# A change to a kernel

A Trainium2 kernel in raw Bass. Each change is traced through the code before it is run; then its result is given, and at the end why.

## The inputs

The reference program's inputs, by name, type and shape:

~~~text
x: float32 [8, 128, 512]
itok_B_1_7: int32 [8]
itok_Bx16_0_63: int32 [8, 16]
itok_B_207_1644: int32 [8]
L0_cond_weight: float32 [512, 512]
L0_cond_bias: float32 [512]
L0_cond_lora_a_weights: float32 [8, 16, 512]
L0_cond_lora_b_weights: float32 [8, 512, 16]
L0_cond_scaling_factors: float32 [8]
L0_attn_w_qkv: float32 [768, 512]
L0_attn_b_qkv: float32 [768]
L0_attn_w_dense: float32 [512, 512]
L0_attn_b_dense: float32 [512]
L0_cond2_Wq: float32 [4096, 512]
L0_cond2_Wk: float32 [1024, 512]
L0_cond2_Wv: float32 [1024, 512]
L0_cond2_Wo: float32 [512, 4096]
L0_cond2_q_norm_w: float32 [128]
L0_cond2_k_norm_w: float32 [128]
L0_cond2_k_cache: float32 [64, 32, 8, 128]
L0_cond2_v_cache: float32 [64, 32, 8, 128]
L0_ffn_W: float32 [512, 512]
L0_ffn_b: float32 [512]
L0_ffn_A: float32 [64, 512]
L0_ffn_B: float32 [512, 64]
L0_ffn_gate_w: float32 [4, 512]
L0_ffn_gate_b: float32 [4]
~~~

## The kernel

This version passes the check below. Parts that the changes do not touch are left out, as marked.

~~~python
from contextlib import ExitStack
import numpy as np
import concourse.bass as bass
from concourse import mybir
ALU = mybir.AluOpType
ACT = mybir.ActivationFunctionType
AX = mybir.AxisListType
F32 = mybir.dt.float32
F32R = mybir.dt.float32r
BF16 = mybir.dt.bfloat16
I32 = mybir.dt.int32
P = 128
B, S, D = 8, 128, 512
KT = D // P
H1, G1, D1 = 32, 8, 16
R1 = 16
C1 = 8
QKV1 = (H1 + 2 * G1) * D1
G, REP, HD = 8, 4, 128
PAGES, PSIZE, NPP = 64, 32, 16
L = PSIZE * NPP
LT = L // P
NT = LT + 1
QKV2 = (REP + 2) * HD
SCALE2 = 1.0 / float(np.sqrt(HD))
EPS = 1e-6
MASKED = -1e30
TWO_PI = (6.28125, 0.0019350051879882812, 3.019916050e-07)
RANKS = (8, 16, 32, 64)
MAXR, NR = 64, 4
W3 = D + NR + MAXR
def wait(eng, sem, value):
    if isinstance(value, int) and value <= 0:
        return
    eng.wait_ge(sem, value)
def hold(eng):
    eng.nop(nofuse=True)
def wide(ap, n):
    return ap.unsqueeze(2).broadcast_to([ap.shape[0], ap.shape[1], n])
def over(ap, n):
    return ap.unsqueeze(1).broadcast_to([ap.shape[0], n, ap.shape[1]])
def phase1(nc, t, x1t_h, x1t_l, ident, consts, raw, raw_in, x1_dram, kv_dram):
    with ExitStack() as ctx:
        sb = lambda n, s, d=F32: ctx.enter_context(nc.sbuf_tensor("a_" + n, s, d))
        sem = lambda n: ctx.enter_context(nc.semaphore("a_" + n))
        ps = ctx.enter_context(nc.psum_tensor("a_ps", [P, 8, 512], F32))
        SC, PT, CTX, M0, M1, M2 = (0, 1), (2, 3), 4, 5, 6, 7
        NQK = H1 + G1
# ... lines 49 to 99 left out
        def slots(eng, slot):
            slot(0)
            with eng.Fori(1, B - 1) as b:
                slot(b)
            slot(B - 1)
        def has_next(b):
            return not (isinstance(b, int) and b == B - 1)
        def has_last(b):
            return not (isinstance(b, int) and b == 0)
        block = ctx.enter_context(nc.Block())
        cond_weights = ((wc, "wc"), (b_cond, "b_cond"))
        qkv_weights = ((wq, "wq"), (b_qkv, "b_qkv"), (cos, "cos"), (sin, "sin"), (ident, "ident"))
        rest = ((blocks, "blocks"), (causal, "causal"), (wd, "wd"), (b_dense, "b_dense"))
        load_tables, table_angles, table_products, table_sines = tables(nc, ctx, t, consts)
        @block.sync
        def _(sp):
            sp.dma_start(adapters[:], t["adapters"]).then_inc(ids_in, 16)
            sp.dma_start(pages[:], t["pages"]).then_inc(ids_in, 16)
            def load(b):
                wait(sp, yt_ps, b)
                wait(sp, low_sb, b)
                sp.dma_start(xt[:], t["xt"][:, :, bass.ds(b, 1), :].rearrange("p k b s -> p k (b s)")).then_inc(xt_in, 16)
                a = sp.value_load(adapters[0:1, bass.ds(b, 1)], min_val=0, max_val=7)
                sp.dma_start(la[:], t["la"][bass.ds(a, 1)].rearrange("a (k p) r -> p (a k) r", p=P)).then_inc(xt_in, 16)
                sp.dma_start(lb[:], t["lb"][bass.ds(a, 1)].rearrange("a r o -> (a r) o")).then_inc(xt_in, 16)
                sp.dma_start(ls[:], t["ls"][bass.ds(a, 1)].rearrange("a r o -> (a r) o")).then_inc(xt_in, 16)
            def load_in(b):
                wait(sp, xb_sb, b)
                sp.dma_start(xin[:], t["x"][bass.ds(b, 1)].rearrange("b s d -> (b s) d")).then_inc(xin_in, 16)
            def store(b):
                sp.wait_ge(x1_sb, b + 1)
                sp.dma_start(x1_dram[bass.ds(b, 1)].rearrange("b s d -> (b s) d"), x1[:]).then_inc(x1_out, 16)
            def gather(b):
                for j in range(NPP):
                    page = sp.value_load(pages[0:1, bass.ds(b * NPP + j, 1)], min_val=0, max_val=PAGES - 1)
                    sp.dma_start(kv_dram[bass.ds(b, 1), :, j * PSIZE:(j + 1) * PSIZE].rearrange("b g s d -> (b g) (s d)"),
                                 t["kv"][bass.ds(page, 1)].rearrange("a g s d -> (a g) (s d)")).then_inc(gathered, 16)
# ... lines 137 to 143 left out
            def slot(b):
                if has_next(b):
                    load(b + 1)
                load_in(b)
                gather(b)
                if has_last(b):
                    store(b - 1)
# ... lines 151 to 155 left out
        def _(pe):
            def low_rank(a):
                pe.wait_ge(xt_in, 64 * (a + 1))
                wait(pe, xl_sb, a - 2)
                for k in range(KT):
                    mm = pe.matmul(ps[0:R1, M0, 0:P], la[:, k], xt[:, k], start=k == 0, stop=k == KT - 1)
                mm.then_inc(low_ps, 1)
# ... lines 163 to 189 left out
            def scores(b, c):
                if c == 0:
                    pe.wait_ge(qt_sb, b + 1)
                if c % 2 == 0:
                    pe.wait_ge(bd_sb, KT * b + c // 2 + 1)
                wait(pe, masked, 8 * b + c - 1)
                pe.matmul(ps[:, SC[c % 2], :], qt[:, c // 2], bd[:, c // 2, 4 * (c % 2):4 * (c % 2) + 4].rearrange("p j s -> p (j s)"),
                          start=True, stop=True).then_inc(sc_ps, 1)
            def turn_probs(b, c):
                pe.wait_ge(exp_done, 8 * b + c + 1)
                n = 4 * b + c // 2
                wait(pe, pt_sb[c % 2], n)
                for j in range(4):
                    mm = pe.transpose(ps[:, PT[c % 2], j * P:(j + 1) * P], pr[:, c % 2, j], ident[:])
                mm.then_inc(pt_ps, 1)
# ... lines 205 to 213 left out
            def turn_context(d):
                pe.wait_ge(cx_sb, d + 1)
                wait(pe, bd_sb, KT * (d + 2 if has_next(d) else d + 1))
                for k in range(KT):
                    mm = pe.transpose(ps[:, M2, k * P:(k + 1) * P], cx[:, k * P:(k + 1) * P], ident[:])
                mm.then_inc(cxt_ps, 1)
            def dense(d):
                pe.wait_ge(cxt_sb, d + 1)
                if has_next(d + 1) and has_next(d):
                    pe.wait_ge(low_sb, d + 3)
                wait(pe, xl_sb, d)
                for k in range(KT):
                    mm = pe.matmul(ps[:, M0, :], cxt[:, k], wd[:, k], start=k == 0, stop=k == KT - 1)
                mm.then_inc(de_ps, 1)
            def turn_x1(d):
                pe.wait_ge(x1_sb, d + 1)
                for k in range(KT):
                    mm = pe.transpose(ps[:, M0, k * P:(k + 1) * P], x1[:, k * P:(k + 1) * P], ident[:])
                mm.then_inc(xt_ps, 1)
            def slot(b):
                nxt, last = has_next(b), has_last(b)
                scores(b, 0)
                if last:
                    context(b - 1, 7)
                if nxt:
                    low_rank(b + 1)
                scores(b, 1)
                if nxt:
                    cond(b + 1)
                if last:
                    turn_context(b - 1)
                turn_probs(b, 0)
                scores(b, 2)
                turn_probs(b, 1)
                scores(b, 3)
                if last:
                    dense(b - 1)
                context(b, 0)
                turn_probs(b, 2)
                context(b, 1)
                scores(b, 4)
                if nxt:
                    project(b + 1)
                turn_probs(b, 3)
                context(b, 2)
                scores(b, 5)
                turn_probs(b, 4)
                context(b, 3)
                if last:
                    turn_x1(b - 1)
                scores(b, 6)
                turn_probs(b, 5)
                context(b, 4)
                scores(b, 7)
                if nxt:
                    turn(b + 1)
                turn_probs(b, 6)
                context(b, 5)
                context(b, 6)
                turn_probs(b, 7)
            low_rank(0)
            pe.wait_ge(cond_in, 16 * len(cond_weights))
            cond(0)
            pe.wait_ge(qkv_in, 16 * len(qkv_weights))
            project(0)
            turn(0)
            pe.wait_ge(rest_in, 16 * len(rest))
            slots(pe, slot)
            context(B - 1, 7)
            turn_context(B - 1)
            dense(B - 1)
            turn_x1(B - 1)
        @block.scalar
        def _(act):
            def low_out(a):
                act.wait_ge(low_ps, a + 1)
                wait(act, yt_ps, a)
                act.activation(low[:], ps[0:R1, M0, 0:P], ACT.Copy, scale=ls[:, 0:1]).then_inc(low_sb, 1)
            def y_out(a):
                act.wait_ge(yt_ps, a + 1)
                wait(act, kv_ps, a)
                for o in range(KT):
                    op = act.activation(yt[:, o], ps[:, M1, o * P:(o + 1) * P], ACT.Identity, bias=b_cond[:, o:o + 1])
                op.then_inc(yt_sb, 1)
            def qt_out(a):
                act.wait_ge(qt_ps, a + 1)
                wait(act, sc_ps, 8 * a)
                act.activation(qt[:].rearrange("p k s -> p (k s)"), ps[:, M1, :], ACT.Copy).then_inc(qt_sb, 1)
            def exponent(b, c):
                act.wait_ge(bias_sb, 8 * b + c + 1)
                wait(act, pt_ps, 8 * b + c - 1)
                for j in range(4):
                    h = 4 * c + j
                    op = act.activation(pr[:, c % 2, j], sm[:, c % 2, j], ACT.Exp, bias=nb[:, h:h + 1],
                                        scale=1.0 / D1, accum_out=rs[:, h:h + 1])
                op.then_inc(exp_done, 1)
            def probs_out(b, c):
                act.wait_ge(pt_ps, 8 * b + c + 1)
                wait(act, pv_done, 8 * b + c - 1)
                act.activation(pt[:, c % 2].rearrange("p j s -> p (j s)"), ps[:, PT[c % 2], :], ACT.Copy).then_inc(pt_sb[1], 1)
            def context_out(d):
                act.wait_ge(cxt_ps, d + 1)
                wait(act, de_ps, d)
                act.activation(cxt[:].rearrange("p k s -> p (k s)"), ps[:, M2, :], ACT.Copy).then_inc(cxt_sb, 1)
            def x1_high(d):
                act.wait_ge(xt_ps, d + 1)
                act.activation(x1t_h[:, bass.ds(d, 1)].rearrange("p b k s -> p (b k s)"), ps[:, M0, :], ACT.Copy).then_inc(xh_sb, 1)
            def slot(b):
                nxt, last = has_next(b), has_last(b)
                exponent(b, 0)
                if nxt:
                    low_out(b + 1)
                exponent(b, 1)
                if nxt:
                    y_out(b + 1)
                if last:
                    context_out(b - 1)
                exponent(b, 2)
                probs_out(b, 1)
                exponent(b, 3)
                exponent(b, 4)
                probs_out(b, 3)
                exponent(b, 5)
                if last:
                    x1_high(b - 1)
                exponent(b, 6)
                probs_out(b, 5)
                if nxt:
                    qt_out(b + 1)
                exponent(b, 7)
                probs_out(b, 7)
            load_tables(act)
            low_out(0)
            act.wait_ge(cond_in, 16 * len(cond_weights))
            y_out(0)
            table_sines(act)
            qt_out(0)
            slots(act, slot)
            context_out(B - 1)
            x1_high(B - 1)
        @block.vector
        def _(dve):
            def qkv_out(a):
                dve.wait_ge(q_ps, a + 1)
                wait(dve, rope_ab, a)
                wait(dve, v_sb, a)
                dve.tensor_tensor(qkv[:, 0:D], ps[:, M2, :], b_qkv[:, 0:D], ALU.add)
                dve.wait_ge(kv_ps, a + 1)
                dve.tensor_tensor(qkv[:, D:], ps[:, M1, 0:QKV1 - D], b_qkv[:, D:], ALU.add).then_inc(qkv_sb, 1)
            def rope_sum(a):
                dve.wait_ge(rope_ab, a + 1)
                wait(dve, kt_ps, a)
                dve.tensor_tensor(qr[:], rope_a[:, 0:H1].rearrange("p h d -> p (h d)"),
                                  rope_b[:, 0:H1].rearrange("p h d -> p (h d)"), ALU.add)
                shape = [P, G1, 4, D1]
                dve.tensor_tensor(kr[:], rope_a[:, H1:].unsqueeze(2).broadcast_to(shape),
                                  rope_b[:, H1:].unsqueeze(2).broadcast_to(shape), ALU.add).then_inc(rope_done, 1)
            def keys_out(a, parts):
                dve.wait_ge(kt_ps, a + 1)
                wait(dve, sc_ps, 8 * a)
                for k in parts:
                    dve.tensor_tensor(bd[:, k], over(ps[:, M2, k * P:(k + 1) * P], 8), wide(blocks[:], P), ALU.mult).then_inc(bd_sb, 1)
            def mask(b, c):
                dve.wait_ge(sc_ps, 8 * b + c + 1)
                wait(dve, exp_done, 8 * b + c - 1)
                hold(dve)
                for j in range(4):
                    h = 4 * c + j
                    op = dve.tensor_tensor_reduce(sm[:, c % 2, j], ps[:, SC[c % 2], j * P:(j + 1) * P], causal[:], 1.0, MASKED,
                                                  ALU.add, ALU.max, mx[:, h:h + 1])
                op.then_inc(masked, 1)
                dve.wait_ge(masked, 8 * b + c + 1)
                dve.tensor_scalar(nb[:, 4 * c:4 * c + 4], mx[:, 4 * c:4 * c + 4], -1.0 / D1, None, ALU.mult).then_inc(bias_sb, 1)
            def probs_out(b, c):
                dve.wait_ge(pt_ps, 8 * b + c + 1)
                wait(dve, pv_done, 8 * b + c - 1)
                dve.tensor_copy(pt[:, c % 2].rearrange("p j s -> p (j s)"), ps[:, PT[c % 2], :]).then_inc(pt_sb[0], 1)
            def invert(b):
                dve.wait_ge(exp_done, 8 * (b + 1))
                wait(dve, cx_sb, b)
                dve.reciprocal(ri[:], rs[:]).then_inc(ri_sb, 1)
            def normalize(b):
                dve.wait_ge(ri_sb, b + 1)
                dve.wait_ge(pv_done, 8 * (b + 1))
                wait(dve, cxt_ps, b)
                dve.tensor_tensor(cx[:].rearrange("p (h d) -> p h d", d=D1), ps[:, CTX, :].rearrange("p (h d) -> p h d", d=D1),
                                  wide(ri[:], D1), ALU.mult).then_inc(cx_sb, 1)
            def residual(d):
                dve.wait_ge(de_ps, d + 1)
                dve.wait_ge(xb_sb, d + 1)
                wait(dve, xt_ps, d)
                wait(dve, x1_out, 16 * d)
                dve.tensor_tensor(x1[:], ps[:, M0, :], xb[:], ALU.add).then_inc(x1_sb, 1)
            def x1_rest(d):
                dve.wait_ge(xh_sb, d + 1)
                dve.tensor_tensor(x1t_l[:, bass.ds(d, 1)].rearrange("p b k s -> p (b k s)"), ps[:, M0, :],
                                  x1t_h[:, bass.ds(d, 1)].rearrange("p b k s -> p (b k s)"), ALU.subtract).then_inc(xl_sb, 1)
            def slot(b):
                nxt, last = has_next(b), has_last(b)
                mask(b, 0)
                if last:
                    normalize(b - 1)
                mask(b, 1)
                probs_out(b, 0)
                mask(b, 2)
                mask(b, 3)
                if last:
                    residual(b - 1)
                probs_out(b, 2)
                mask(b, 4)
                if nxt:
                    qkv_out(b + 1)
                mask(b, 5)
                probs_out(b, 4)
                mask(b, 6)
                if nxt:
                    rope_sum(b + 1)
                mask(b, 7)
                if last:
                    x1_rest(b - 1)
                if nxt:
                    keys_out(b + 1, range(1))
                probs_out(b, 6)
                if nxt:
                    keys_out(b + 1, range(1, KT))
                invert(b)
            table_angles(dve)
            dve.wait_ge(qkv_in, 16 * len(qkv_weights))
            qkv_out(0)
            table_products(dve)
            rope_sum(0)
            dve.wait_ge(rest_in, 16 * len(rest))
            keys_out(0, range(KT))
            slots(dve, slot)
            normalize(B - 1)
            residual(B - 1)
            x1_rest(B - 1)
        @block.gpsimd
        def _(pool):
            def rope(a):
                pool.wait_ge(qkv_sb, a + 1)
                wait(pool, rope_done, a)
                qk = qkv[:, 0:NQK * D1].rearrange("p (h d) -> p h d", d=D1)
                half = D1 // 2
                pool.tensor_tensor(rope_a[:], qk, over(cos[:], NQK), ALU.mult)
                pool.tensor_tensor(rope_b[:, :, 0:half], qk[:, :, half:], over(sin[:, 0:half], NQK), ALU.mult)
                pool.tensor_tensor(rope_b[:, :, half:], qk[:, :, 0:half], over(sin[:, half:], NQK), ALU.mult).then_inc(rope_ab, 1)
            def values(a):
                pool.wait_ge(qkv_sb, a + 1)
                wait(pool, pv_done, 8 * a)
                hold(pool)
                pool.tensor_copy(v[:].rearrange("p g d -> p (g d)"), qkv[:, NQK * D1:]).then_inc(v_sb, 1)
            def with_bias(b):
                pool.wait_ge(xin_in, 16 * (b + 1))
                wait(pool, x1_sb, b)
                pool.tensor_tensor(xb[:], xin[:], b_dense[:], ALU.add).then_inc(xb_sb, 1)
            def slot(b):
                with_bias(b)
                if has_next(b):
                    rope(b + 1)
                    values(b + 1)
            pool.wait_ge(qkv_in, 16 * len(qkv_weights))
            rope(0)
            values(0)
            pool.wait_ge(rest_in, 16 * len(rest))
            slots(pool, slot)
def tables(nc, ctx, t, consts):
    mask_row, mask_col, cw, sw = consts
    sb = lambda n, s, d=F32: ctx.enter_context(nc.sbuf_tensor("t_" + n, s, d))
    sem = lambda n: ctx.enter_context(nc.semaphore("t_" + n))
    lens = sb("lens", [P, B], I32)
    lenf = sb("lenf", [P, B])
    key_row = sb("key_row", [P, L])
    key_col = sb("key_col", [P, LT])
    token = sb("token", [P, 1])
    inv = sb("inv", [P, HD // 2])
    norms = sb("norms", [P, 2, HD])
    pos = sb("pos", [P, B])
    angle = sb("angle", [P, B, HD // 2])
    turns = sb("turns", [P, B, HD // 2])
    sine = sb("sine", [P, B, HD // 2])
    half_sine = sb("half_sine", [P, B, HD // 2])
    minus_sine = sb("minus_sine", [P, B, HD // 2])
# ... lines 497 to 499 left out
    def load_tables(act):
        for dst, name in loads:
            act.dma_start(dst[:], t[name]).then_inc(loaded, 16)
    done = [0]
    def then(dve, op):
        done[0] += 1
        op.then_inc(step, 1)
        dve.wait_ge(step, done[0])
    def table_angles(dve):
        dve.wait_ge(loaded, 16 * len(loads))
        then(dve, dve.tensor_copy(lenf[:], lens[:]))
        then(dve, dve.tensor_scalar(pos[:], lenf[:], token[:, 0:1], None, ALU.add))
        then(dve, dve.tensor_tensor(angle[:], wide(pos[:], HD // 2), over(inv[:], B), ALU.mult))
        then(dve, dve.tensor_scalar(turns[:], angle[:], 1.0 / (2 * np.pi), 12582912.0, ALU.mult, ALU.add))
        then(dve, dve.tensor_scalar(turns[:], turns[:], 12582912.0, None, ALU.subtract))
        for part in TWO_PI:
            then(dve, dve.scalar_tensor_tensor(out=angle[:], in0=turns[:], scalar=-part, in1=angle[:], op0=ALU.mult, op1=ALU.add))
        then(dve, dve.tensor_scalar(angle[:], angle[:], 3.1415925, -3.1415925, ALU.min, ALU.max))
        for b in range(B):
            dve.tensor_scalar(mask_row[:, b], key_row[:], lenf[:, b:b + 1], MASKED, ALU.is_ge, ALU.mult)
            dve.tensor_scalar(mask_col[:, b], key_col[:], lenf[:, b:b + 1], MASKED, ALU.is_ge, ALU.mult)
    def table_products(dve):
        dve.wait_ge(sines, 2)
        then(dve, dve.tensor_tensor(cosine[:], half_sine[:], half_sine[:], ALU.mult))
        then(dve, dve.tensor_scalar(cosine[:], cosine[:], -2.0, 1.0, ALU.mult, ALU.add))
        then(dve, dve.tensor_scalar(minus_sine[:], sine[:], -1.0, None, ALU.mult))
        then(dve, dve.tensor_scalar(norms[:, 0], norms[:, 0], SCALE2, None, ALU.mult))
        h = HD // 2
        for kind in range(2):
            lo, hi = norms[:, kind, 0:h], norms[:, kind, h:]
            dve.tensor_tensor(cw[:, :, kind, 0:h], cosine[:], over(lo, B), ALU.mult)
            dve.tensor_tensor(cw[:, :, kind, h:], cosine[:], over(hi, B), ALU.mult)
            dve.tensor_tensor(sw[:, :, kind, 0:h], minus_sine[:], over(hi, B), ALU.mult)
            dve.tensor_tensor(sw[:, :, kind, h:], sine[:], over(lo, B), ALU.mult)
    def table_sines(act):
        act.wait_ge(step, 9)
        act.activation(sine[:], angle[:], ACT.Sin).then_inc(sines, 1)
        act.activation(half_sine[:], angle[:], ACT.Sin, scale=0.5).then_inc(sines, 1)
    return load_tables, table_angles, table_products, table_sines
def phase2_consts(nc, ctx):
    sb = lambda n, s, d: ctx.enter_context(nc.sbuf_tensor(n, s, d))
    return (sb("mask_row", [P, B, L], BF16), sb("mask_col", [P, B, LT], F32),
            sb("cw", [P, B, 2, HD], F32), sb("sw", [P, B, 2, HD], F32))
class Item:
    def __init__(self, g, b):
        self.g, self.b = (g, b) if b < B else (g + 1, b - B)
        self.n = self.g * B + self.b
    def ahead(self, k):
        return Item(self.g, self.b + k)
    def before(self):
        if isinstance(self.n, int) and self.n == 0:
            return None
        return Item(self.g, self.b - 1) if self.b else Item(self.g - 1, B - 1)
    def exists(self):
        return not (isinstance(self.g, int) and self.g >= G)
def phase2(nc, t, x1t_h, x1t_l, ident, consts, raw, raw_in, w_h, w_l, hacc, kv_dram):
    mask_row, mask_col, cw, sw = consts
    with ExitStack() as ctx:
        sb = lambda n, s, d=F32: ctx.enter_context(nc.sbuf_tensor("b_" + n, s, d))
        sem = lambda n: ctx.enter_context(nc.semaphore("b_" + n))
        ps = ctx.enter_context(nc.psum_tensor("b_ps", [P, 8, 512], F32))
        MX, ST, OT, SM, PJQ, PJK = (0, 1), (2, 3), 4, 5, 6, 7
# ... lines 562 to 578 left out
        NP, NH = 4, 4
# ... lines 580 to 587 left out
        o_h, o_l = sb("o_h", [P, REP * P], F32R), sb("o_l", [P, REP * P], F32R)
        const_sb = sem("const_sb")
        wh_sb, wl_sb, cache_in = sem("wh_sb"), sem("wl_sb"), sem("cache_in")
        k_ps, q_ps, kc_ps, qt_ps, kn_ps = sem("k_ps"), sem("q_ps"), sem("kc_ps"), sem("qt_ps"), sem("kn_ps")
# ... lines 592 to 600 left out
        rinvh_sb, rinvl_sb, rdiagl_sb = sem("rinvh_sb"), sem("rinvl_sb"), sem("rdiagl_sb")
        on_sb, oh_sb, ol_sb, h_sb = sem("on_sb"), sem("oh_sb"), sem("ol_sb"), sem("h_sb")
        def slots(eng, slot):
            def head(g):
                for b in range(B):
                    slot(Item(g, b))
            head(0)
            with eng.Fori(1, G - 1) as g:
                head(g)
            head(G - 1)
        def flat(ap):
            return ap.rearrange("p a b -> p (a b)")
        def width_of(g, c):
            if isinstance(g, int) and g == G:
                return W3
            return QKV2 if c < KT else D
        block = ctx.enter_context(nc.Block())
        @block.sync
        def _(sp):
            def chunk(g, c):
                i = 8 * g + c
                wait(sp, wl_sb, i - KT + 1)
                if isinstance(g, int) and g == G:
                    src = t["w3"][c:c + 1]
                else:
                    src = t["w2"][bass.ds(g, 1), c] if c < KT else t["wo2"][bass.ds(g, 1), c - KT]
                sp.dma_start(raw[:, c % KT, 0:src.shape[-1]], src.rearrange("g p n -> (g p) n")).then_inc(raw_in[c % KT], 16)
            def rows(m):
                wait(sp, kc_ps, m.n)
                wait(sp, vcl_sb, m.n)
                src = kv_dram[m.b, bass.ds(m.g, 1)].rearrange("g (t p) d -> p (g t) d", p=P)
                sp.dma_start(cache[:], src).then_inc(cache_in, 16)
            def slot(m):
                if m.ahead(2).exists():
                    rows(m.ahead(2))
                if m.b == 3:
                    for c in range(KT):
                        chunk(m.g + 1, c)
                if m.b == 7 and m.ahead(1).exists():
                    for c in range(KT, 2 * KT):
                        chunk(m.g + 1, c)
# ... lines 642 to 647 left out
        def _(pe):
            def three(out, lhs, rhs, start=True, stop=True):
                pe.matmul(out, lhs[0], rhs[0], start=start, stop=False)
                pe.matmul(out, lhs[0], rhs[1], start=False, stop=False)
                return pe.matmul(out, lhs[1], rhs[0], start=False, stop=stop)
            def project(m, bank, cols, done):
                for k in range(KT):
                    if m.b == 0:
                        pe.wait_ge(wl_sb, 8 * m.g + k + 1)
                    mm = three(ps[:, bank, 0:cols.stop - cols.start], (x1t_h[:, m.b, k], x1t_l[:, m.b, k]),
                               (w_h[:, k, cols], w_l[:, k, cols]), k == 0, k == KT - 1)
                mm.then_inc(done, 1)
            def project_kv(m):
                wait(pe, knl_sb, m.n)
                project(m, PJK, slice(REP * HD, QKV2), k_ps)
            def project_q(m):
                wait(pe, qtl_sb, m.n)
                project(m, PJQ, slice(0, REP * HD), q_ps)
            def turn_cache(m):
                pe.wait_ge(cache_in, 16 * (m.n + 1))
                pe.wait_ge(tq_sb, m.n + 1)
                pe.wait_ge(vnl_sb, m.n + 1)
                for i in range(LT):
                    mm = pe.transpose(ps[:, PJK, i * P:(i + 1) * P], cache[:, i, 0:HD], ident[:])
                mm.then_inc(kc_ps, 1)
            def turn_q(m):
                pe.wait_ge(rope_sb, m.n + 1)
                for h in range(REP):
                    mm = pe.transpose(ps[:, PJQ, h * P:(h + 1) * P], ra[:, h], ident[:])
                mm.then_inc(qt_ps, 1)
            def turn_new(m):
                pe.wait_ge(kcl_sb, m.n + 1)
                pe.transpose(ps[:, PJK, 0:P], ra[:, REP], ident[:]).then_inc(kn_ps, 1)
            def row_scores(m, i):
# ... lines 682 to 687 left out
                if i < REP:
                    mm = pe.matmul(ps[:, bank, :], qt_h[:, k, i * P:(i + 1) * P], kt_h[:, k, 0:L], start=True, stop=True)
                else:
                    for h in range(REP):
                        mm = pe.matmul(ps[:, bank, h * P:(h + 1) * P], qt_h[:, k, h * P:(h + 1) * P], kt_h[:, k, L:],
# ... lines 693 to 705 left out
            def values(m, i):
                k, j = m.b % 2, (NT * m.b + i) % NH
                if i == 0:
                    wait(pe, oraw_sb, m.n)
                    pe.wait_ge(vcl_sb, m.n + 1)
                pe.wait_ge(pl_sb, NT * m.n + i + 1)
                v = (v_h[:, k, i], v_l[:, k, i]) if i < LT else (vn_h[:, m.b % 4], vn_l[:, m.b % 4])
                three(ps[:, OT, :], v, (p_h[:, j], p_l[:, j]), i == 0, i == LT).then_inc(pv_ps, 1)
            def sums(m):
                pe.wait_ge(psum_sb, LT * (m.n + 1))
                wait(pe, h_sb, m.n)
                for h in range(REP):
                    mm = pe.matmul(ps[:, SM, h:h + 1], psum[:, h * P:(h + 1) * P], ones[:], start=True, stop=True)
                mm.then_inc(sum_ps, 1)
            def spread(m):
                pe.wait_ge(rdiag_sb, m.n + 1)
                pe.wait_ge(rdiagl_sb, m.n + 1)
                pe.matmul(ps[:, SM, :], ones_r[:], flat(rdiag_h[:]), start=True, stop=False)
                pe.matmul(ps[:, SM, :], ones_r[:], flat(rdiag_l[:]), start=False, stop=True).then_inc(spread_ps, 1)
            def out_product(m):
                pe.wait_ge(ol_sb, m.n + 1)
                pe.wait_ge(wl_sb, 8 * (m.g + 1))
                for h in range(REP):
                    tile = slice(h * P, (h + 1) * P)
                    mm = three(ps[:, SM, :], (o_h[:, tile], o_l[:, tile]), (wo_h[:, h], wo_l[:, h]), h == 0, h == REP - 1)
                mm.then_inc(wo_ps, 1)
            def slot(m):
                one, two, last = m.ahead(1), m.ahead(2), m.before()
                scores(m, 0)
                scores(m, 1)
                if one.exists():
                    turn_cache(one)
                scores(m, 2)
                if last:
                    spread(last)
                values(m, 0)
                if one.exists():
                    turn_q(one)
                    turn_new(one)
                scores(m, 3)
                values(m, 1)
                if one.exists():
                    row_scores(one, 0)
                    row_scores(one, 1)
                scores(m, 4)
                values(m, 2)
                if last:
                    out_product(last)
                if one.exists():
                    row_scores(one, 2)
                if one.exists():
                    row_scores(one, 3)
                if two.exists():
                    project_q(two)
                if one.exists():
                    row_scores(one, 4)
                if two.exists():
                    project_kv(two)
                values(m, 3)
                values(m, 4)
                sums(m)
            pe.wait_ge(const_sb, 5)
            zero, one = Item(0, 0), Item(0, 1)
            project_q(zero)
            project_kv(zero)
            turn_cache(zero)
            turn_q(zero)
            turn_new(zero)
            project_q(one)
            project_kv(one)
            for i in range(NT):
                row_scores(zero, i)
            slots(pe, slot)
            spread(Item(G - 1, B - 1))
            out_product(Item(G - 1, B - 1))
        @block.scalar
        def _(act):
            def weights(g, cs):
                for c in cs:
                    i = 8 * g + c
                    act.wait_ge(raw_in[c % KT], 16 * (2 * g + c // KT + 1))
                    if c == 0:
                        wait(act, q_ps, 8 * g)
                    if c == KT:
                        wait(act, wo_ps, 8 * g)
                    width = width_of(g, c)
                    dst = w_h[:, c, 0:width] if c < KT else wo_h[:, c - KT]
                    act.activation(dst, raw[:, c % KT, 0:width], ACT.Copy).then_inc(wh_sb, 1)
            def new_kv(m):
                act.wait_ge(k_ps, m.n + 1)
                act.activation(tq[:, REP], ps[:, PJK, 0:HD], ACT.Square, accum_out=ss[:, REP:REP + 1]).then_inc(sq_sb, 1)
                wait(act, pv_ps, NT * (m.n - 3))
                act.activation(vn_h[:, m.b % 4], ps[:, PJK, HD:2 * HD], ACT.Copy).then_inc(vnh_sb, 1)
            def squares(m):
                act.wait_ge(q_ps, m.n + 1)
                wait(act, rstd_sb, m.n)
                wait(act, rb_sb, m.n)
                wait(act, rab_sb, m.n)
                for h in range(REP):
                    act.activation(tq[:, h], ps[:, PJQ, h * P:(h + 1) * P], ACT.Square, accum_out=ss[:, h:h + 1])
            def normalize(m):
                act.wait_ge(rstd_sb, m.n + 1)
                act.wait_ge(vnl_sb, m.n + 1)
                act.activation(tq[:, REP], ps[:, PJK, 0:HD], ACT.Copy, scale=rstd[:, REP:REP + 1])
                for h in range(REP):
                    op = act.activation(tq[:, h], ps[:, PJQ, h * P:(h + 1) * P], ACT.Copy, scale=rstd[:, h:h + 1])
                op.then_inc(tq_sb, 1)
            def cache_keys(m):
                act.wait_ge(kc_ps, m.n + 1)
                wait(act, st_ps, NT * (m.n - 1))
                act.activation(kt_h[:, m.b % 2, 0:L], ps[:, PJK, :], ACT.Copy).then_inc(kch_sb, 1)
            def cache_values(m):
                act.wait_ge(cache_in, 16 * (m.n + 1))
                wait(act, pv_ps, NT * (m.n - 1))
                act.activation(v_h[:, m.b % 2], cache[:, :, HD:], ACT.Copy).then_inc(vch_sb, 1)
            def queries(m):
                act.wait_ge(qt_ps, m.n + 1)
                act.activation(qt_h[:, m.b % 2], ps[:, PJQ, :], ACT.Copy).then_inc(qth_sb, 1)
            def new_keys(m):
                act.wait_ge(kn_ps, m.n + 1)
                act.activation(kt_h[:, m.b % 2, L:], ps[:, PJK, 0:P], ACT.Copy).then_inc(knh_sb, 1)
            def exponent(m, i):
                s = NT * m.b + i
                act.wait_ge(st_ps, NT * m.n + i + 1)
                wait(act, pl_sb, NT * m.n + i + 1 - NP)
                before = LT * m.n + i if i == 4 else LT * (m.n - 1) + i + 1
                before = LT * m.n + 1 if i == 4 else before
                wait(act, psum_sb, before)
                bias = mask_col[:, m.b, i:i + 1] if i < LT else 0.0
                act.activation(pf[:, s % NP], ps[:, ST[s % 2], :], ACT.Exp, bias=bias).then_inc(exp_sb, 1)
            def high(m, i):
                s = NT * m.b + i
                act.wait_ge(exp_sb, NT * m.n + i + 1)
                wait(act, pv_ps, NT * m.n + i + 1 - NH)
                act.activation(p_h[:, s % NH], pf[:, s % NP], ACT.Copy).then_inc(ph_sb, 1)
            def output_raw(m):
                act.wait_ge(pv_ps, NT * (m.n + 1))
                wait(act, ol_sb, m.n)
                act.activation(on[:], ps[:, OT, :], ACT.Copy).then_inc(oraw_sb, 1)
            def output(m):
                act.wait_ge(on_sb, m.n + 1)
                wait(act, wo_ps, m.n)
                act.activation(o_h[:], on[:], ACT.Copy).then_inc(oh_sb, 1)
            def slot(m):
                one, two = m.ahead(1), m.ahead(2)
                exponent(m, 0)
                high(m, 0)
                exponent(m, 1)
                if one.exists():
                    cache_keys(one)
                high(m, 1)
                exponent(m, 2)
                high(m, 2)
                if one.exists():
                    queries(one)
                    new_keys(one)
                if m.before():
                    output(m.before())
                exponent(m, 3)
                high(m, 3)
                if one.exists():
                    cache_values(one)
                if m.b == 6:
                    weights(m.g + 1, range(KT))
                exponent(m, 4)
                high(m, 4)
                if m.b == 0:
                    weights(m.g, range(KT, 2 * KT))
                if two.exists():
                    squares(two)
                    new_kv(two)
                output_raw(m)
                if two.exists():
                    normalize(two)
# ... lines 880 to 894 left out
        def _(dve):
            def weights(g, cs):
                for c in cs:
                    dve.wait_ge(wh_sb, 8 * g + c + 1)
                    width = width_of(g, c)
                    h, l = (w_h[:, c, 0:width], w_l[:, c, 0:width]) if c < KT else (wo_h[:, c - KT], wo_l[:, c - KT])
                    dve.tensor_tensor(l, raw[:, c % KT, 0:width], h, ALU.subtract).then_inc(wl_sb, 1)
            def new_values(m):
                dve.wait_ge(vnh_sb, m.n + 1)
                dve.tensor_tensor(vn_l[:, m.b % 4], ps[:, PJK, HD:2 * HD], vn_h[:, m.b % 4], ALU.subtract).then_inc(vnl_sb, 1)
            def cache_keys(m):
                dve.wait_ge(kch_sb, m.n + 1)
                dve.tensor_tensor(kt_l[:, m.b % 2, 0:L], ps[:, PJK, :], kt_h[:, m.b % 2, 0:L], ALU.subtract).then_inc(kcl_sb, 1)
# ... lines 908 to 915 left out
                op.then_inc(rb_sb, 1)
            def rope(m):
                dve.wait_ge(rab_sb, m.n + 1)
                dve.wait_ge(rb_sb, m.n + 1)
                dve.tensor_tensor(ra[:], ra[:], rb[:], ALU.add).then_inc(rope_sb, 1)
            def queries(m):
                dve.wait_ge(qth_sb, m.n + 1)
                dve.tensor_tensor(qt_l[:, m.b % 2], ps[:, PJQ, :], qt_h[:, m.b % 2], ALU.subtract).then_inc(qtl_sb, 1)
            def new_keys(m):
                dve.wait_ge(knh_sb, m.n + 1)
                dve.tensor_tensor(kt_l[:, m.b % 2, L:], ps[:, PJK, 0:P], kt_h[:, m.b % 2, L:], ALU.subtract).then_inc(knl_sb, 1)
            def maxima(m, i):
                s = NT * m.b + i
                dve.wait_ge(mx_ps, NT * m.n + i + 1)
                bank = MX[s % 2]
                if i < REP:
                    wait(dve, mx_sb, NT * m.n + i - (1 if i else 2))
                    hold(dve)
                    dve.tensor_tensor_reduce(unread[:, i % 2], ps[:, bank, :], mask_row[:, m.b], 1.0, MASKED, ALU.add, ALU.max,
                                             m_old[:, i:i + 1]).then_inc(mx_sb, 1)
                else:
                    dve.tensor_reduce(m_new[:], ps[:, bank, :].rearrange("p (h s) -> p h s", h=REP), AX.X, ALU.max).then_inc(mx_sb, 1)
            def diagonal(m):
                dve.wait_ge(mx_sb, NT * (m.n + 1))
                dve.tensor_tensor(m_all[:], m_old[:], m_new[:], ALU.max).then_inc(mall_sb, 1)
                dve.wait_ge(mall_sb, m.n + 1)
                wait(dve, st_ps, NT * m.n)
                dve.tensor_tensor(diag[:], over(ident[:], REP), wide(m_all[:], P), ALU.mult).then_inc(diag_sb, 1)
            def low(m, i):
                s = NT * m.b + i
                dve.wait_ge(ph_sb, NT * m.n + i + 1)
                dve.tensor_tensor(p_l[:, s % NH], pf[:, s % NP], p_h[:, s % NH], ALU.subtract).then_inc(pl_sb, 1)
            def invert(m):
                dve.wait_ge(sum_ps, m.n + 1)
                wait(dve, rdiag_sb, m.n)
                wait(dve, spread_ps, m.n)
                dve.reciprocal(rinv[:], ps[:, SM, 0:REP]).then_inc(rinv_sb, 1)
                dve.wait_ge(rinv_sb, m.n + 1)
                dve.tensor_copy(rinv_h[:], rinv[:]).then_inc(rinvh_sb, 1)
                dve.wait_ge(rinvh_sb, m.n + 1)
                dve.tensor_tensor(rinv_l[:], rinv[:], rinv_h[:], ALU.subtract).then_inc(rinvl_sb, 1)
                dve.wait_ge(rinvl_sb, m.n + 1)
                dve.tensor_tensor(rdiag_l[:], over(ident[:], REP), wide(rinv_l[:], P), ALU.mult).then_inc(rdiagl_sb, 1)
            def divide(m):
                dve.wait_ge(spread_ps, m.n + 1)
                dve.wait_ge(oraw_sb, m.n + 1)
                wait(dve, ol_sb, m.n)
                dve.tensor_tensor(on[:], ps[:, SM, :], on[:], ALU.mult).then_inc(on_sb, 1)
            def output(m):
                dve.wait_ge(oh_sb, m.n + 1)
                dve.tensor_tensor(o_l[:], on[:], o_h[:], ALU.subtract).then_inc(ol_sb, 1)
            def accumulate(m):
                dve.wait_ge(wo_ps, m.n + 1)
                if not isinstance(m.n, int) or m.n:
                    wait(dve, h_sb, m.n)
                else:
                    dve.wait_ge(const_sb, 4)
                dve.tensor_tensor(hacc[:, m.b], ps[:, SM, :], hacc[:, m.b], ALU.add).then_inc(h_sb, 1)
            def slot(m):
                one, two, last = m.ahead(1), m.ahead(2), m.before()
                if last:
                    invert(last)
                if one.exists():
                    rope_swapped(one)
                low(m, 0)
                if one.exists():
                    rope(one)
                    cache_keys(one)
                low(m, 1)
                if last:
                    divide(last)
                low(m, 2)
                if one.exists():
                    queries(one)
                    new_keys(one)
                if last:
                    output(last)
                if one.exists():
                    maxima(one, 0)
                low(m, 3)
                if one.exists():
                    maxima(one, 1)
                if m.b == 6:
                    weights(m.g + 1, range(KT))
                if last:
                    accumulate(last)
                if one.exists():
                    maxima(one, 2)
                low(m, 4)
                if m.b == 0:
                    weights(m.g, range(KT, 2 * KT))
                if one.exists():
                    maxima(one, 3)
                    maxima(one, 4)
                    diagonal(one)
                if two.exists():
                    new_values(two)
            dve.memset(ones[:], 1.0).then_inc(const_sb, 1)
            dve.memset(hacc[:], 0.0).then_inc(const_sb, 1)
            dve.memset(minus_ones[:].bitcast(F32), -1.0).then_inc(const_sb, 1)
            dve.memset(ones_r[:].bitcast(F32), 1.0).then_inc(const_sb, 1)
            zero, one = Item(0, 0), Item(0, 1)
            weights(0, range(KT))
            new_values(zero)
            rope_swapped(zero)
            cache_keys(zero)
            rope(zero)
            queries(zero)
            new_keys(zero)
            new_values(one)
            for i in range(NT):
                maxima(zero, i)
            diagonal(zero)
            slots(dve, slot)
            last = Item(G - 1, B - 1)
            invert(last)
            divide(last)
            output(last)
            accumulate(last)
        @block.gpsimd
        def _(pool):
            def rms(m):
                pool.wait_ge(sq_sb, m.n + 1)
                wait(pool, tq_sb, m.n)
                hold(pool)
                pool.tensor_scalar(rstd[:], ss[:], 1.0 / HD, EPS, ALU.mult, ALU.add).then_inc(ms_sb, 1)
                pool.wait_ge(ms_sb, m.n + 1)
                pool.tensor_tensor(rstd[:], rstd[:], half[:], ALU.pow).then_inc(rstd_sb, 1)
            def rope(m):
                pool.wait_ge(tq_sb, m.n + 1)
                wait(pool, kn_ps, m.n)
                pool.tensor_tensor(ra[:, 0:REP], tq[:, 0:REP], over(cw[:, m.b, 0], REP), ALU.mult)
                pool.tensor_tensor(ra[:, REP], tq[:, REP], cw[:, m.b, 1], ALU.mult).then_inc(rab_sb, 1)
            def inverses(m):
                pool.wait_ge(rinvh_sb, m.n + 1)
                wait(pool, spread_ps, m.n)
                pool.tensor_tensor(rdiag_h[:], over(ident[:], REP), wide(rinv_h[:], P), ALU.mult).then_inc(rdiag_sb, 1)
            def cache_values(m):
                pool.wait_ge(vch_sb, m.n + 1)
                pool.tensor_tensor(v_l[:, m.b % 2], cache[:, :, HD:], v_h[:, m.b % 2], ALU.subtract).then_inc(vcl_sb, 1)
            def add(m, i):
                s = NT * m.b + i
                pool.wait_ge(exp_sb, NT * m.n + i + 1)
                if i == 1:
                    wait(pool, sum_ps, m.n)
                    first = pf[:, (s - 1) % NP]
                else:
                    pool.wait_ge(psum_sb, LT * m.n + i - 1)
                    first = psum[:]
                pool.tensor_tensor(psum[:], first, pf[:, s % NP], ALU.add).then_inc(psum_sb, 1)
            def slot(m):
                one, two, last = m.ahead(1), m.ahead(2), m.before()
                if last:
                    inverses(last)
                if one.exists():
                    rope(one)
                add(m, 1)
                add(m, 2)
                add(m, 3)
                if one.exists():
                    cache_values(one)
                add(m, 4)
                if two.exists():
                    rms(two)
            pool.memset(half[:], -0.5).then_inc(const_sb, 1)
            pool.wait_ge(const_sb, 5)
            zero, one = Item(0, 0), Item(0, 1)
            rms(zero)
            rope(zero)
            cache_values(zero)
            rms(one)
            slots(pool, slot)
            inverses(Item(G - 1, B - 1))
def phase3(nc, t, ident, w_h, w_l, hacc, x1_dram, out):
    with ExitStack() as ctx:
        sb = lambda n, s, d=F32: ctx.enter_context(nc.sbuf_tensor("c_" + n, s, d))
        sem = lambda n: ctx.enter_context(nc.semaphore("c_" + n))
        ps = ctx.enter_context(nc.psum_tensor("c_ps", [P, 8, 512], F32))
        HT, F, GL, LO = (0, 1), (2, 3), (4, 5), (6, 7)
        NX = NR + MAXR
        bt = sb("bt", [MAXR, D])
        b_ffn = sb("b_ffn", [P, D])
        b_gate = sb("b_gate", [P, NR])
        first = sb("first", [P, NR])
        most = sb("most", [P, MAXR])
        x1 = sb("x1", [P, B, D])
        ht_h, ht_l = sb("ht_h", [P, 2, KT, P], F32R), sb("ht_l", [P, 2, KT, P], F32R)
        sc = sb("sc", [P, 2, NR])
        top = sb("top", [P, 2])
        weight = sb("weight", [P, 2, NR])
        expert = sb("expert", [P, 2])
        low = sb("low", [P, 2, MAXR])
        lowt = sb("lowt", [MAXR, 2, P])
        y = sb("y", [P, 2, D])
        weights_in, x1_in, stored = sem("weights_in"), sem("x1_in"), [sem("stored0"), sem("stored1")]
        ht_ps, hth_sb, htl_sb, gl_ps, f_ps = sem("ht_ps"), sem("hth_sb"), sem("htl_sb"), sem("gl_ps"), sem("f_ps")
        sc_sb, top_sb, weight_sb = sem("sc_sb"), sem("top_sb"), sem("weight_sb")
        expert_sb, low_sb = sem("expert_sb"), sem("low_sb")
        lowt_ps, lowt_sb, xb_sb, y_sb = sem("lowt_ps"), sem("lowt_sb"), sem("xb_sb"), sem("y_sb")
        def flat(ap):
            return ap.rearrange("p a b -> p (a b)")
        block = ctx.enter_context(nc.Block())
        weights = ((bt, "bt"), (b_gate, "b_gate"), (first, "first"), (most, "most"), (b_ffn, "b_ffn"))
        @block.sync
        def _(sp):
            for dst, name in weights:
                sp.dma_start(dst[:], t[name]).then_inc(weights_in, 16)
            sp.dma_start(x1[:], x1_dram.rearrange("b s d -> s b d")).then_inc(x1_in, 16)
            for b in range(B):
                sp.wait_ge(y_sb, b + 1)
                sp.dma_start(out[b], y[:, b % 2]).then_inc(stored[b % 2], 16)
            for k in range(2):
                sp.wait_ge(stored[k], 16 * (B // 2))
        @block.tensor
        def _(pe):
            def turn(b):
                wait(pe, htl_sb, b - 1)
                for i in range(KT):
                    mm = pe.transpose(ps[:, HT[b % 2], i * P:(i + 1) * P], hacc[:, b, i * P:(i + 1) * P], ident[:])
                mm.then_inc(ht_ps, 1)
            def product(bank, b, cols, closed):
                h, l = (ht_h[:, b % 2], ht_l[:, b % 2])
                for i in range(KT):
                    pe.matmul(bank, h[:, i], w_h[:, i, cols], start=i == 0, stop=False)
                    pe.matmul(bank, h[:, i], w_l[:, i, cols], start=False, stop=False)
                    mm = pe.matmul(bank, l[:, i], w_h[:, i, cols], start=False, stop=closed and i == KT - 1)
                return mm
            def gate(b):
                pe.wait_ge(htl_sb, b + 1)
                wait(pe, low_sb, b - 1)
                product(ps[:, GL[b % 2], 0:NX], b, slice(D, W3), True).then_inc(gl_ps, 1)
            def ffn(b):
                wait(pe, y_sb, b - 1)
                product(ps[:, F[b % 2], :], b, slice(0, D), False)
            def low_rank(b):
                k = b % 2
                pe.wait_ge(low_sb, b + 1)
                wait(pe, lowt_sb, b - 1)
                pe.transpose(ps[0:MAXR, LO[k], 0:P], low[:, k], ident[:]).then_inc(lowt_ps, 1)
            def add_low_rank(b):
                pe.wait_ge(lowt_sb, b + 1)
                pe.matmul(ps[:, F[b % 2], :], lowt[:, b % 2], bt[:], start=False, stop=True).then_inc(f_ps, 1)
# ... lines 1158 to 1172 left out
            def h_out(b):
                act.wait_ge(ht_ps, b + 1)
                wait(act, f_ps, b - 1)
                act.activation(flat(ht_h[:, b % 2]), ps[:, HT[b % 2], :], ACT.Copy).then_inc(hth_sb, 1)
# ... lines 1177 to 1184 left out
        def _(dve):
            def h_rest(b):
                dve.wait_ge(hth_sb, b + 1)
                dve.tensor_tensor(flat(ht_l[:, b % 2]), ps[:, HT[b % 2], :], flat(ht_h[:, b % 2]), ALU.subtract).then_inc(htl_sb, 1)
            h_rest(0)
            dve.wait_ge(weights_in, 16 * len(weights))
            for b in range(B):
                k = b % 2
                dve.wait_ge(gl_ps, b + 1)
                dve.tensor_tensor(sc[:, k], ps[:, GL[k], 0:NR], b_gate[:], ALU.add).then_inc(sc_sb, 1)
                dve.wait_ge(sc_sb, b + 1)
                dve.tensor_reduce(top[:, k:k + 1], sc[:, k], AX.X, ALU.max).then_inc(top_sb, 1)
# ... lines 1197 to 1209 left out
                wait(dve, stored[k], 16 * (b // 2))
                dve.tensor_tensor(y[:, k], ps[:, F[k], :], x1[:, b], ALU.add).then_inc(y_sb, 1)
        @block.gpsimd
        def _(pool):
            pool.wait_ge(weights_in, 16 * len(weights))
            pool.wait_ge(x1_in, 16)
            for b in range(B):
                pool.tensor_tensor(x1[:, b], x1[:, b], b_ffn[:], ALU.add).then_inc(xb_sb, 1)
def build_program(nc, t, out):
    x1_dram = nc.dram_tensor("x1", [B, S, D], F32).ap()
    kv_dram = nc.dram_tensor("kv_of_batch", [B, G, L, 2 * HD], F32).ap()
    with ExitStack() as ctx:
        sb = lambda n, s, d=F32: ctx.enter_context(nc.sbuf_tensor(n, s, d))
        ident = sb("ident", [P, P])
        raw = sb("raw", [P, KT, QKV2])
        raw_in = [ctx.enter_context(nc.semaphore(f"raw_in{c}")) for c in range(KT)]
        with ExitStack() as inner:
            sb2 = lambda n, s, d: inner.enter_context(nc.sbuf_tensor(n, s, d))
# ... lines 1228 to 1230 left out
            phase1(nc, t, x1t_h, x1t_l, ident, consts, raw, raw_in, x1_dram, kv_dram)
            hacc = sb2("hacc", [P, B, D], F32)
            w_h = sb2("w_h", [P, KT, QKV2], F32R)
            w_l = sb2("w_l", [P, KT, QKV2], F32R)
            phase2(nc, t, x1t_h, x1t_l, ident, consts, raw, raw_in, w_h, w_l, hacc, kv_dram)
            phase3(nc, t, ident, w_h, w_l, hacc, x1_dram, out)
def host_arrays(**i):
    f = lambda a: np.ascontiguousarray(a)
# ... lines 1239 to 1250 left out
    def by_kind(w):
        w = w.reshape(G1, 6, D1, *w.shape[1:])
        return np.concatenate([w[:, 0:4].reshape(H1 * D1, *w.shape[3:]), w[:, 4].reshape(G1 * D1, *w.shape[3:]),
                               w[:, 5].reshape(G1 * D1, *w.shape[3:])])
# ... lines 1255 to 1284 left out
def kernel(**inputs):
# ... lines 1286 to 1289 left out
    t = {name: nc.dram_tensor(f"in_{name}", a.shape, mybir.dt.from_np(a.dtype), kind="ExternalInput").ap()
         for name, a in arrays.items()}
    out = nc.dram_tensor("out", [B, S, D], F32, kind="ExternalOutput").ap()
# ... lines 1293 to 1296 left out
~~~

## The check

Each version is built for the chip and then run in the instruction-level simulator with its race detector on. The run must end, and the outputs must be finite and agree with the reference within bounds. A version can fail by a data race, a semaphore race, a deadlock, NaN or inf, wrong values, a read of memory that it has not written, or a refusal by the build. The simulator fills memory that was never written with NaN and refuses most reads of bytes that still belong to an earlier tile.

## Change 1, to the kernel above

~~~diff
--- before.py
+++ after.py
@@ -421,6 +421,8 @@
                     residual(b - 1)
                 probs_out(b, 2)
                 mask(b, 4)
+                if not last:
+                    table_products(dve)
                 if nxt:
                     qkv_out(b + 1)
                 mask(b, 5)
@@ -429,18 +431,17 @@
                 if nxt:
                     rope_sum(b + 1)
                 mask(b, 7)
-                if last:
-                    x1_rest(b - 1)
                 if nxt:
                     keys_out(b + 1, range(1))
                 probs_out(b, 6)
                 if nxt:
                     keys_out(b + 1, range(1, KT))
+                if last:
+                    x1_rest(b - 1)
                 invert(b)
             table_angles(dve)
             dve.wait_ge(qkv_in, 16 * len(qkv_weights))
             qkv_out(0)
-            table_products(dve)
             rope_sum(0)
             dve.wait_ge(rest_in, 16 * len(rest))
             keys_out(0, range(KT))
@@ -764,7 +765,7 @@
                 values(m, 3)
                 values(m, 4)
                 sums(m)
-            pe.wait_ge(const_sb, 5)
+            pe.wait_ge(const_sb, 4)
             zero, one = Item(0, 0), Item(0, 1)
             project_q(zero)
             project_kv(zero)
@@ -966,11 +967,11 @@
                 dve.tensor_tensor(o_l[:], on[:], o_h[:], ALU.subtract).then_inc(ol_sb, 1)
             def accumulate(m):
                 dve.wait_ge(wo_ps, m.n + 1)
-                if not isinstance(m.n, int) or m.n:
+                if isinstance(m.g, int) and m.g == 0:
+                    dve.tensor_copy(hacc[:, m.b], ps[:, SM, :]).then_inc(h_sb, 1)
+                else:
                     wait(dve, h_sb, m.n)
-                else:
-                    dve.wait_ge(const_sb, 4)
-                dve.tensor_tensor(hacc[:, m.b], ps[:, SM, :], hacc[:, m.b], ALU.add).then_inc(h_sb, 1)
+                    dve.tensor_tensor(hacc[:, m.b], ps[:, SM, :], hacc[:, m.b], ALU.add).then_inc(h_sb, 1)
             def slot(m):
                 one, two, last = m.ahead(1), m.ahead(2), m.before()
                 if last:
@@ -1011,7 +1012,6 @@
                 if two.exists():
                     new_values(two)
             dve.memset(ones[:], 1.0).then_inc(const_sb, 1)
-            dve.memset(hacc[:], 0.0).then_inc(const_sb, 1)
             dve.memset(minus_ones[:].bitcast(F32), -1.0).then_inc(const_sb, 1)
             dve.memset(ones_r[:].bitcast(F32), 1.0).then_inc(const_sb, 1)
             zero, one = Item(0, 0), Item(0, 1)
@@ -1078,7 +1078,7 @@
                 if two.exists():
                     rms(two)
             pool.memset(half[:], -0.5).then_inc(const_sb, 1)
-            pool.wait_ge(const_sb, 5)
+            pool.wait_ge(const_sb, 4)
             zero, one = Item(0, 0), Item(0, 1)
             rms(zero)
             rope(zero)
~~~

### Trace

1. Hunks, in order.
   - DVE phase-1 slot, after `mask(b, 4)`: gains `if not last: table_products(dve)` (sems `sines`, `step`; buffers cosine, cw, sw).
   - Same slot: `x1_rest(b - 1)` moves behind the last `keys_out` (bank M0, x1t_l, sem xl_sb).
   - DVE prologue: `table_products(dve)` leaves its place between `qkv_out(0)` and `rope_sum(0)`.
   - PE phase 2: `wait_ge(const_sb, 5)` becomes 4.
   - `accumulate`: items with an integer `m.g` equal to 0 copy bank SM into `hacc[:, m.b]`; the others wait on h_sb and add.
   - DVE prologue of phase 2: the memset of `hacc` and its const_sb increment go.
   - Pool: const_sb 5 becomes 4.

2. How often is the moved `table_products` emitted? `slots` calls `slot(0)`, then `slot(b)` with a register b, then `slot(7)`. `has_last(b)` is `not (isinstance(b, int) and b == 0)`, hence False only for `slot(0)`. One emission, outside the loop. The Python counter `done` stands at 9 after `table_angles` (lenf, pos, angle, turns twice, three parts, clamp) and runs 10 to 13 in `table_products`. No other printed user of `step` falls in between, and `table_sines` waits for exactly 9.

3. Can DVE stall for ever on `dve.wait_ge(sines, 2)` in slot 0? ACT's order is `y_out(0)`, `table_sines(act)`, `qt_out(0)`, `slots`. The Sin activations need only step 9, which DVE reaches before `qkv_out(0)`. Moreover, `scores(0, 0)` waits for `qt_sb`, whose increment is issued after the Sin pair, and DVE needs those scores for `mask(0, 0)`. No cycle appears.

4. Do the inputs of `table_products` survive until then? `sine`, `half_sine`, `minus_sine` and `norms` are separate tensors allocated in phase 1's `ctx`, and only functions in `tables` touch them in printed code. The definition of `cosine` is left out, but `tables` receives only nc, ctx, t and consts. The four preliminary products each pass through `then`, which waits for completion before the dependent op, as the Trainium skill's Vector engine page demands by saying a DRAIN does not make a same-engine read-after-write safe. cw and sw have no printed reader before phase 2. This move holds on the printed lines.

5. Later `x1_rest`: who waits for xl_sb? `low_rank(a)` waits a - 2 and `dense(d)` waits d.
   - At PE slot b=1, `low_rank(2)` waits 0, and `dense(0)` waits 0.
   - At b=4, `low_rank(5)` waits 3, meaning `x1_rest(2)`, issued in DVE slot 3. `dense(3)` also waits 3.
   - At b=7 there is no low_rank; `dense(6)` waits 6, meaning `x1_rest(5)` in DVE slot 6.

   Every target lies in an earlier DVE slot. The newly preceding `keys_out(b + 1, range(1, KT))` waits for kt_ps b + 2 and sc_ps 8(b + 1), both from PE slot b, whose printed waits do not include `x1_rest(b - 1)`. The bodies of `cond`, `project`, `turn` and `context` are left out, so any xl_sb wait there cannot be traced.

6. Does the longer life of M0 expose a bank conflict? `x1_rest(d)` starts after `xh_sb`, hence after the ACT read of M0. The next PE write of M0 is `low_rank(d + 3)` (or `dense(d + 1)` in the tail), which waits for xl_sb d + 1. The two xl_sb waits guard it.

7. const_sb: printed increments are now ones, minus_ones, ones_r on DVE and half on Pool, four in all. A wait for 4 therefore needs all four, on PE and on Pool, so no partial subset meets it. The removed `dve.wait_ge(const_sb, 4)` in `accumulate` guarded only the hacc memset. Whether the omitted ACT lines also wait on const_sb is not shown.

8. New `tensor_copy(hacc[:, m.b], ps[:, SM, :])`: a DVE read of PSUM after `wait_ge(wo_ps, m.n + 1)`, fp32 to SBUF, which the PSUM page permits. h_sb still rises by one per item, as `sums`'s `wait(pe, h_sb, m.n)` expects. Different items of head 0 write different columns of hacc, so the dropped h_sb wait orders nothing needed here.

9. With the memset gone, is each of the eight columns of hacc written by a copy before an add reads it? In the DVE slot, `accumulate(last)` uses `last = m.before()`, one item late. `head(0)` runs Items (0,0) to (0,7) with integer g:
   - m=(0,0): `before()` returns None, as n is 0.
   - m=(0,1): accumulates (0,0), copy to column 0.
   - m=(0,4): accumulates (0,3), copy to column 3.
   - m=(0,7): accumulates (0,6), copy to column 6.

   Item (0,7) has not been accumulated when `head(0)` ends.

10. Item (0,7) comes up in the next slot, m=(g,0), inside `with eng.Fori(1, G - 1) as g`. There `before()` takes `Item(self.g - 1, B - 1)`. g is a loop register, so `self.g - 1` is an expression, not an int. The test `isinstance(m.g, int) and m.g == 0` is decided while the code is emitted and is False. The else branch is emitted: `wait(dve, h_sb, m.n)`, then `dve.tensor_tensor(hacc[:, m.b], ps[:, SM, :], hacc[:, m.b], ALU.add)` with m.b = 7.

11. On the first trip g is 1 and m.n evaluates to 0·8 + 7 = 7. h_sb is 7 after the seven copies, so the wait passes. The add reads `hacc[:, 7]`, bytes 14336 to 16383 of the 16 KiB per partition. Does any printed line write them before? The copies reach columns 0 to 6 only, the memset was the sole whole-buffer writer, and hacc is allocated after phase 1 and written nowhere else before this. Nothing closes the question: those bytes are either never written or left from a released phase-1 tensor.

12. Remaining trips: g=2 reads column 7 after it was summed from the bad value, and columns 0 to 6 are sound. The tail `Item(G - 1, B - 1)` has integer g = 3 and takes the add. Phase 3 then transposes `hacc[:, 7]` for batch 7, so the garbage would reach the output.

13. Weighing: the phase-1 moves and the const_sb counts close on printed lines. The first fault met is the add on `hacc[:, 7]` in the first Fori trip, certain on every schedule because no instruction initializes that column. The forecast is a read of memory that was never written or that holds an earlier tensor's data; NaN or wrong values in batch 7 would be its consequences if the read itself were let through.

Verdict before the run: it reads memory that it has not written, or goes out of bounds (chance of passing: 4 in 100).

### Result

The version read memory that it had not written, or went out of bounds.

~~~text
RuntimeError: Attempt to read data for sbuf tensor hacc (id: 66) accessed memory that's potentially conflicting with
  - a_wq (line 44, 
~~~

## Trying a fix

Steps 10 and 11 found this fault. The message names a read of `hacc` whose bytes may conflict with `wq` of phase 1, and is cut after "line 44,". That fits the Fori add on `hacc[:, 7]`. Only that column needs a zero, counted on `const_sb`.

~~~diff
--- before.py
+++ after.py
@@ -766,5 +766,5 @@
                 values(m, 4)
                 sums(m)
-            pe.wait_ge(const_sb, 4)
+            pe.wait_ge(const_sb, 5)
             zero, one = Item(0, 0), Item(0, 1)
             project_q(zero)
@@ -1013,4 +1013,5 @@
                     new_values(two)
             dve.memset(ones[:], 1.0).then_inc(const_sb, 1)
+            dve.memset(hacc[:, B - 1], 0.0).then_inc(const_sb, 1)
             dve.memset(minus_ones[:].bitcast(F32), -1.0).then_inc(const_sb, 1)
             dve.memset(ones_r[:].bitcast(F32), 1.0).then_inc(const_sb, 1)
@@ -1079,5 +1080,5 @@
                     rms(two)
             pool.memset(half[:], -0.5).then_inc(const_sb, 1)
-            pool.wait_ge(const_sb, 4)
+            pool.wait_ge(const_sb, 5)
             zero, one = Item(0, 0), Item(0, 1)
             rms(zero)
~~~

Column 7 is zero before its first add, while columns 0 to 6 still start with copies. `const_sb` gets four DVE increments and one from Pool, so waits for 5 count all. PE passes that wait before any `wo_ps` increment, which orders the zeroing before the add without a further DVE wait. The remaining risk is a fault in the moved phase-1 work, where some PE bodies are left out; it looks small. Chance of passing: 89 in 100.

The patched version passed the check.

The run confirms that a zero in column 7 is enough for the check; the patched version was not run on a chip. The patch cures the fault and adds no wait: the two waits go back to 5. It gives up one eighth of the dropped memset, and keeps the copies and the phase-1 moves. Unrolling `head(1)` in `slots` would instead give item (0,7) an int head and a copy.

## Why change 1 failed

The rule comes from the message and the check: most reads of bytes that still belong to an earlier tensor are refused, this add's among them, so each slice of `hacc` needs a write before its first add. Before the change, `dve.memset(hacc[:], 0.0)` gave every column that write, whichever branch Python chose. On a chip the add would put leftover phase-1 bytes into batch 7's sum, by the code: harm, not run.

The trace in hindsight. The forecast was right, and by the true cause. Steps 9 to 11 decided it. Step 12 is false in its counts: `G` is 8, not 4, so the remaining trips run from g=2 to g=6, and the tail `Item(G - 1, B - 1)` has g = 7, not 3. It still takes the add, so the forecast does not change. Step 11 left open whether the bytes were "never written or left from a released phase-1 tensor"; the message settles the latter. The moved `table_products` and `x1_rest`, closed in steps 2 to 6, also stand in the patched version, so the check met no fault in them there. Step 5 rested partly on left-out bodies, as it said, and step 4 on the unseen definition of `cosine`.

To carry over. When a zeroing memset is replaced by a first-trip copy chosen by a Python test, list which items reach that test with an int index, above all the one carried from the unrolled head into the register loop, and check that every slice still gets its first write.
